# A change to a kernel

A Trainium2 kernel in Tile for eight cores. Each change is traced through the code before it is run; then its result is given, and at the end why.

## The inputs

From the reference program:

~~~python
kernel_name = 'mk_adaln_ffn_d1_seqx_r2_54912a'
_drawn_inputs = setup_float32
def setup_float32(seed: int=0):
    np.random.seed(seed)
    _w = jnp.asarray
    def _rec_inputs():
        import jax
        import jax.numpy as jnp
        _rk = jax.random.key(0)
        x = -7.109e-05 + 0.9999 * jax.random.normal(jax.random.fold_in(_rk, 1), (8, 512, 512), jnp.float32)
        _lenS = 512 - jax.random.randint(jax.random.fold_in(_rk, 7), (8,), 0, max(1, 512 // 4) + 1, jnp.int32)
        _lenS2 = 512 - jax.random.randint(jax.random.fold_in(_rk, 8), (8,), 0, max(1, 512 // 4) + 1, jnp.int32)
        cond_512 = 0.0061147 + 1.02565 * jax.random.normal(jax.random.fold_in(_rk, 11), (8, 256), jnp.float32)
        return (x, cond_512)
    x, cond_512 = _rec_inputs()
    def _L0_cond_setup():
        import jax, jax.numpy as jnp
        import numpy as np
        W_DIM = 256
        CLAMP = 256.0
        key = jax.random.key(0)
        ks = jax.random.split(key, 6)
        B, L, C = (8, 4096, 512)
        return {'x': jax.random.normal(ks[0], (B, L, C), dtype=jnp.float32), 'w': jax.random.normal(ks[1], (B, W_DIM), dtype=jnp.float32), 'weight': jax.random.normal(ks[2], (C, C), dtype=jnp.float32), 'bias': jax.random.normal(ks[3], (C,), dtype=jnp.float32), 'affine_w': jax.random.normal(ks[4], (C, W_DIM), dtype=jnp.float32), 'affine_b': jnp.ones((C,), dtype=jnp.float32)}
    _L0_cond_all = _L0_cond_setup()
    _L0_cond_in = {k: v for k, v in _L0_cond_all.items() if k in ('weight', 'bias', 'affine_w', 'affine_b')}
    del _L0_cond_all
    def _L0_ffn_setup():
        import jax, jax.numpy as jnp
        import numpy as np
        from math import ceil
        CAPACITY_FACTOR = 2.0
        MIN_CAPACITY = 4
        key = jax.random.key(0)
        ks = jax.random.split(key, 4)
        B, S, D, Di, E = (4, 1024, 512, 2048, 8)
        x = jax.random.normal(ks[0], (B, S, D), dtype=jnp.float32)
        Wr = jax.random.normal(ks[1], (D, E), dtype=jnp.float32) * D ** (-0.5)
        W1 = jax.random.normal(ks[2], (E, D, Di), dtype=jnp.float32) * D ** (-0.5)
        b1 = jnp.zeros((E, Di), dtype=jnp.float32)
        W2 = jax.random.normal(ks[3], (E, Di, D), dtype=jnp.float32) * Di ** (-0.5)
        b2 = jnp.zeros((E, D), dtype=jnp.float32)
        return {'x': x, 'Wr': Wr, 'W1': W1, 'b1': b1, 'W2': W2, 'b2': b2}
    _L0_ffn_all = _L0_ffn_setup()
    _L0_ffn_in = {k: v for k, v in _L0_ffn_all.items() if k in ('Wr', 'W1', 'b1', 'W2', 'b2')}
    del _L0_ffn_all
    return {'x': x, 'cond_512': cond_512, 'L0_cond_weight': _L0_cond_in['weight'], 'L0_cond_bias': _L0_cond_in['bias'], 'L0_cond_affine_w': _L0_cond_in['affine_w'], 'L0_cond_affine_b': _L0_cond_in['affine_b'], 'L0_ffn_Wr': _L0_ffn_in['Wr'], 'L0_ffn_W1': _L0_ffn_in['W1'], 'L0_ffn_b1': _L0_ffn_in['b1'], 'L0_ffn_W2': _L0_ffn_in['W2'], 'L0_ffn_b2': _L0_ffn_in['b2']}
def setup_float32(seed=0):
    import zlib
    import numpy as np
    out = dict(_drawn_inputs(seed))
    spreads = {'L0_cond_affine_b': (1.0, 0.2), 'L0_ffn_b1': (0.0, 0.272), 'L0_ffn_b2': (0.0, 0.1)}
    factors = {}
    for name, (base, spread) in spreads.items():
        noise = np.random.default_rng([zlib.crc32(name.encode()), seed]).standard_normal(out[name].shape)
        drawn = base * np.exp(spread * noise) if base else spread * noise
        out[name] = jnp.asarray(drawn.astype(out[name].dtype))
    for name, factor in factors.items():
        out[name] = (out[name] * factor).astype(out[name].dtype)
    return out
def setup_inputs():
    return {k: jnp.asarray(v).astype(jnp.bfloat16) for k, v in setup_float32(0).items()}
~~~

## The kernel

This version passes the check below. Parts that the changes do not touch are left out, as marked.

~~~python
import numpy as np
from concourse import mybir
import concourse.bass as bass
from concourse.libnrt import PhysicalAddress, get_dma_mask_from_physical, logical_to_physical_core_id
RG = [list(range(8))]
BF = mybir.dt.bfloat16
F16 = mybir.dt.float16
F32 = mybir.dt.float32
I16 = mybir.dt.int16
U32 = mybir.dt.uint32
ALU = mybir.AluOpType
ACT = mybir.ActivationFunctionType
AX = mybir.AxisListType
AXES = ("core_a", "core_b", "hbm")
PIECES = ((0, 256), (256, 128), (384, 128))
ROUNDS = 5
BITS = 4
def input_shard_spec():
    return {
        "x": (AXES, None, None),
        "cond_512": (AXES, None),
        "L0_ffn_W1": (AXES, None, None),
        "L0_ffn_b1": (AXES, None),
        "L0_ffn_W2": (AXES, None, None),
        "L0_ffn_b2": (AXES, None),
    }
def _pack(cols):
    out, off, o = [], {}, 0
    for n, a in cols.items():
        off[n] = (o, a.shape[1])
        o += a.shape[1]
        out.append(a)
    return np.concatenate(out, 1), off
def _consts():
    p = np.arange(128)
    f = {}
    f["ident"] = np.eye(128)
    f["rk"] = np.stack([(p % 16 + 1) * 2.0 ** (-BITS * (i + 1)) for i in range(ROUNDS)], 1)
    b = {}
    b["ident"] = np.eye(128)
    h = {}
    h["tri"] = (p[:, None] < p[None, :]) - 8192.0 * np.eye(128)
    h["ones"] = np.ones((128, 128))
    r = np.zeros((128, 16))
    r[p, p % 16] = 1.0
    h["r16"] = r
    fi = np.arange(32)
    h["row"] = p[:, None] * 4 + (fi % 4)[None, :] + 512 * (fi // 4)[None, :] - 2048
    jc = np.tile(np.repeat(np.arange(8) * 128 - 8192, 32), (128, 1))
    return _pack(f), _pack(b), _pack(h), jc.astype(np.int16)
def rows_to_owners(cc, sems, dense, rcv):
    n = 4 // len(rcv)
    rows = dense[:].rearrange("(s p t) d -> s p t d", s=8, p=128)
    for q, r in enumerate(rcv):
        inc = cc.remote_dma_broadcast_einops(
            r.rearrange("p s t d -> p s (t d)"),
            rows[:, :, q * n : (q + 1) * n, :].rearrange("s p t d -> s p (t d)"),
            remote_sem=sems[q], rearrange="R S p f -> S p R f",
        )
        cc.wait_inc(sems[q], inc, acquire=[r])
def to_rank0(tc, cc, sems, sent, fin, oall, order):
    for arm in tc.SwitchCoreId([mybir.EngineType.Pool]):
        rank = arm.logical % 8
        chip = [logical_to_physical_core_id(arm.logical - rank + r, arm.node_id_4, trn_type="TRN2") for r in range(8)]
        reach = [get_dma_mask_from_physical(src, chip[0]) for src in chip]
        masks = [sum(1 << e for e in [e for e in range(16) if m >> e & 1][:8]) for m in reach]
        pa = PhysicalAddress.from_phys(chip[0])
        for q in order:
            cc.remote_dma(
                oall[q][:, rank], fin[:, 2 * q : 2 * q + 2, :], remote_sem=sems[q], pid=pa.pnc, routing_id=pa.rid,
                dma_engine_mask=masks[rank], local_sem=sent,
            )
        cc.wait_inc(sent, 2 * bin(masks[rank]).count("1"), acquire_for_writing=[fin[:]])
        if rank == 0:
            for q in order:
                cc.wait_inc(sems[q], sum(bin(m).count("1") for m in masks), acquire=[oall[q][:]])
def kernel(tc, ins, outs):
    import ml_dtypes
    nc = tc.nc
    out = outs[0]
    (cf_np, cf_off), (cb_np, cb_off), (ch_np, ch_off), jc_np = _consts()
    cf_d = nc.inline_tensor(cf_np.astype(np.float32), name="constf")
    cb_d = nc.inline_tensor(cb_np.astype(ml_dtypes.bfloat16), name="constb")
    ch_d = nc.inline_tensor(ch_np.astype(np.float16), name="consth")
    jc_d = nc.inline_tensor(jc_np, name="constj")
    with (
        tc.sbuf_pool(name="sb", bufs=1) as sb,
        tc.tile_pool(name="dr", bufs=1, space=bass.MemoryType.DRAM) as dr,
    ):
        frctx = tc.tile_pool(name="fr", bufs=1)
        fr = frctx.__enter__()
# ... lines 92 to 100 stand in the diff
        ch = fr.tile([128, ch_np.shape[1]], F16, name="ch")
        cf = fr.tile([128, cf_np.shape[1]], F32, name="cf")
        jc = fr.tile([128, 256], I16, name="jc")
        bcol = sb.tile([128, 4], BF, name="bcol")
        wr = sb.tile([128, 4, 8], BF, name="wr")
        w1 = sb.tile([128, 4, 2048], BF, name="w1", tag="w1rcv")
        w2 = sb.tile([128, 16, 512], BF, name="w2")
        b1 = sb.tile([128, 16], BF, name="b1")
        b2 = sb.tile([128, 512], BF, name="b2")
        def CB(n):
            o, w = cb_off[n]
            return cb[:, o : o + w]
        def CH(n):
            o, w = ch_off[n]
            return ch[:, o : o + w]
# ... lines 116 to 274 stand in the diff
                sown[:], sc[:], remote_sem=cc.sems[0], rearrange="R p S t -> S p R t"
            )
            cc.wait_inc(cc.sems[0], inc, acquire=[sown[:]])
            inc = cc.remote_dma_broadcast_einops(
                yall[:].rearrange("(r p t) d -> r p (t d)", r=8, p=128), yr[:].rearrange("p t d -> p (t d)"),
                remote_sem=cc.sems[1], repeat="R p f -> S R p f",
            )
            cc.wait_inc(cc.sems[1], inc, acquire=[yall[:]])
# ... lines 283 to 292 stand in the diff
            src = so[:, 2 * th_ : 2 * th_ + 2].unsqueeze(3).to_broadcast([128, 2, 8, 16])
            if th_ == 0:
                nc.vector.tensor_copy(out=srp[:], in_=src)
            else:
                nc.scalar.copy(out=srp[:], in_=src)
# ... lines 298 to 304 stand in the diff
        lork = RK[:, 1:2]
        for i in range(ROUNDS):
            cnt = sb.tile([128, 1], F16, name="cnt", tag="cnt", bufs=2)
            jk = fr.tile([128, 512], BF, name="jk")
            nc.vector.tensor_scalar(
                out=jk[:], in0=prf, scalar1=th, scalar2=0.0, op0=ALU.is_ge, op1=ALU.add, accum_out=cnt[:]
            )
            if i > 0:
                lo2 = sb.tile([128, 1], F32, name=f"lo{i}")
                if lo is None:
                    nc.vector.tensor_scalar(out=lo2[:], in0=n[:], scalar1=step, scalar2=None, op0=ALU.mult)
                else:
                    nc.vector.tensor_scalar(out=lo2[:], in0=n[:], scalar1=step, scalar2=lo, op0=ALU.mult, op1=ALU.add)
                lo = lo2[:]
                lk = sb.tile([128, 1], F32, name=f"lk{i}")
                nxt = RK[:, i + 1 : i + 2] if i < ROUNDS - 1 else 2.0 ** (-BITS * ROUNDS)
                nc.vector.tensor_scalar(out=lk[:], in0=lo, scalar1=nxt, scalar2=None, op0=ALU.add)
                lork = lk[:]
            pc = ps.tile([128, 16], F32, name="pc", tag="sm")
            nc.tensor.matmul(pc[:], cnt[:].to_broadcast([128, 128]), CH("r16"), start=True, stop=True)
            warm_pe(3, pw)
            n = sb.tile([128, 1], F32, name=f"n{i}")
            jn = fr.tile([128, 16], F32, name="jn")
            nc.vector.tensor_scalar(
                out=jn[:], in0=pc[:], scalar1=1023.5, scalar2=0.0, op0=ALU.is_ge, op1=ALU.add, accum_out=n[:]
            )
            step = 2.0 ** (-BITS * (i + 1))
            th2 = sb.tile([128, 1], F32, name=f"th{i}")
            nc.vector.tensor_scalar(out=th2[:], in0=n[:], scalar1=step, scalar2=lork, op0=ALU.mult, op1=ALU.add)
            th = th2[:]
        lo2 = sb.tile([128, 1], F32, name="lo_last")
        nc.vector.tensor_scalar(out=lo2[:], in0=n[:], scalar1=step, scalar2=lo, op0=ALU.mult, op1=ALU.add)
        lo = lo2[:]
        mk = fr.tile([128, 64], F16, name="mk")
        nc.vector.tensor_scalar(out=mk[:, 0:32], in0=sv, scalar1=th, scalar2=None, op0=ALU.is_ge)
        nc.vector.scalar_tensor_tensor(
            out=mk[:, 32:64], in0=sv, scalar=lo, in1=mk[:, 0:32], op0=ALU.is_ge, op1=ALU.subtract
        )
        ptot = ps.tile([128, 64], F32, name="ptot", tag="sm")
        ptri = ps.tile([128, 64], F32, name="ptri", tag="sm")
        nc.tensor.matmul(ptot[:], CH("ones"), mk[:], start=True, stop=True)
        nc.tensor.matmul(ptri[:], CH("tri"), mk[:], start=True, stop=True)
        warm_pe(5, pw)
        scn = fr.tile([128, 65], F32, name="scn")
        nc.vector.memset(scn[:, 0:1], 0.0)
        nc.vector.tensor_tensor_scan(
            out=scn[:, 1:65], data0=ptot[:], data1=mk[:], initial=0.0, op0=ALU.add, op1=ALU.bypass
        )
        pos = fr.tile([128, 64], F32, name="pos")
        nc.vector.tensor_tensor(out=pos[:], in0=ptri[:], in1=scn[:, 0:64], op=ALU.add)
        posi = fr.tile([128, 32], I16, name="posi")
        nc.vector.tensor_tensor(out=posi[:], in0=pos[:, 0:32], in1=pos[:, 32:64], op=ALU.min)
        plo = fr.tile([128, 32], I16, name="plo")
        phi = fr.tile([128, 32], I16, name="phi")
        nc.vector.tensor_scalar(out=plo[:], in0=posi[:], scalar1=127, scalar2=None, op0=ALU.bitwise_and)
        nc.vector.tensor_scalar(out=phi[:], in0=posi[:], scalar1=-128, scalar2=None, op0=ALU.bitwise_and)
        ob = fr.tile([128, 8, 32], F16, name="ob")
        obr = fr.tile([128, 8, 32], F16, name="obr")
        oa = fr.tile([128, 128, 32], F16, name="oa")
        pi = ps.tile([128, 8], F32, name="pi", tag="sm")
        def lo_onehot(f0, f1):
            nc.vector.tensor_tensor(
                out=oa[:, :, f0:f1], in0=iot[:, :, f0:f1],
                in1=plo[:, f0:f1].unsqueeze(1).to_broadcast([128, 128, f1 - f0]), op=ALU.is_equal,
            )
        nc.vector.tensor_tensor(
            out=ob[:], in0=jc[:].rearrange("p (j f) -> p j f", f=32),
            in1=phi[:].unsqueeze(1).to_broadcast([128, 8, 32]), op=ALU.is_equal,
        )
        for f0 in range(0, 32, 8):
            lo_onehot(f0, f0 + 8)
            if f0 == 0:
                nc.vector.tensor_tensor(
                    out=obr[:], in0=ob[:], in1=CH("row").unsqueeze(1).to_broadcast([128, 8, 32]), op=ALU.mult
# ... lines 379 to 386 stand in the diff
        man0.__exit__(None, None, None)
        psctx.__exit__(None, None, None)
        frctx.__exit__(None, None, None)
        with (
            tc.tile_pool(name="ps2", bufs=2, space=bass.MemoryType.PSUM, reuse_waits="tile") as ps,
            tc.tile_pool(name="lt", bufs=1, reuse_waits="tile") as lt,
        ):
            man = tc.manual_schedule(
                engines={mybir.EngineType.Pool, mybir.EngineType.PE, mybir.EngineType.DVE}
            )
            man.__enter__()
            ysT = sb.tile([128, 4, 1024], BF, name="ysT")
            hT = lt.tile([128, 16, 1024], BF, name="hT")
            ysels = []
            for j in range(8):
                ysel = sb.tile([128, 512], BF, name=f"ysel{j}")
                ysels.append(ysel)
                nc.gpsimd.indirect_dma_start(
                    out=ysel[:], out_offset=None, in_=yall[:, :],
                    in_offset=bass.IndirectOffsetOnAxis(ap=idx[:, j : j + 1], axis=0),
                )
            G = sb.tile([128, 8], F32, name="G")
            for j in range(8):
                nc.gpsimd.indirect_dma_start(
                    out=G[:, j : j + 1], out_offset=None, in_=stab[:, :],
                    in_offset=bass.IndirectOffsetOnAxis(ap=idx[:, j : j + 1], axis=0),
                )
            b1f = sb.tile([128, 16], F32, name="b1f")
            nc.vector.tensor_copy(out=b1f[:], in_=b1[:])
            def rows_t(j):
                pt = ps.tile([128, 512], BF, name="pt2", tag="tp2")
                for d in range(4):
                    nc.tensor.transpose(
                        pt[:, d * 128 : (d + 1) * 128], ysels[j][:, d * 128 : (d + 1) * 128], CB("ident")
                    )
                nc.vector.tensor_copy(
                    out=ysT[:, :, j * 128 : (j + 1) * 128], in_=pt[:].rearrange("p (d s) -> p d s", d=4)
                )
            def ffn1(s0, sn, m):
                ph = ps.tile([128, 512], F32, name="ph", tag="mm2", bufs=6)
                for d in range(4):
                    nc.tensor.matmul(
                        ph[:, 0:sn], w1[:, d, m * 128 : (m + 1) * 128], ysT[:, d, s0 : s0 + sn],
                        start=(d == 0), stop=(d == 3),
                    )
                nc.scalar.activation(
                    out=hT[:, m, s0 : s0 + sn], in_=ph[:, 0:sn], func=ACT.Gelu, bias=b1f[:, m : m + 1]
                )
            rows_t(0)
            for m in range(16):
                ffn1(0, 128, m)
                if m in (2, 6, 10):
                    rows_t({2: 1, 6: 2, 10: 3}[m])
            for m in range(16):
                ffn1(128, 384, m)
                if m < 4:
                    rows_t(4 + m)
            nc.gpsimd.tensor_copy(out=w2[:, 0, 0:1], in_=ysels[7][:, 0:1])
            nc.sync.dma_start(out=w2[:], in_=ins["L0_ffn_W2"][0].rearrange("(t p) c -> p t c", p=128))
            zero = sb.tile([128, 512], BF, name="zero")
            nc.gpsimd.tensor_copy(out=zero[:, 0:1], in_=ysels[7][:, 0:1])
            nc.gpsimd.memset(zero[:], 0.0)
            dense = [dr.tile([4096, n], BF, name=f"dense{i}") for i, (_, n) in enumerate(PIECES)]
            for i, (_, n) in enumerate(PIECES):
                nc.sync.dma_start(
                    out=dense[i][:].rearrange("(p a b) d -> p a (b d)", p=128, b=512 // n),
                    in_=zero[:].unsqueeze(1).to_broadcast([128, 32 * n // 512, 512]),
                )
            oall = [[lt.tile([128, 8, 2, 256], BF, name=f"oall{h}_{q}") for q in range(2)] for h in range(2)]
            for o in oall[0] + oall[1]:
                nc.gpsimd.memset(o[:], 0.0)
            for m in range(16):
                ffn1(512, 512, m)
            gb2 = lt.tile([128, 8, 512], BF, name="gb2")
            for j in range(8):
                nc.vector.tensor_scalar(out=gb2[:, j, :], in0=b2[:], scalar1=G[:, j : j + 1], scalar2=None, op0=ALU.mult)
            rcv0 = sb.tile([128, 2, 8, 2, 256], BF, name="rcv0", tag="w1rcv")
            rcv = [
                [rcv0[:, q] for q in range(2)],
                [lt.tile([128, 8, 4, 128], BF, name="rcv1")],
# ... lines 467 to 470 left out
            def ffn2(i, j):
                c0, n = PIECES[i]
                po = ps.tile([128, 256], F32, name="po", tag="mm2", bufs=6)
# ... lines 474 to 478 left out
                ct = lt.tile([128, n], BF, name="ct", tag=f"ct{n}", bufs=8 if n == 256 else 16)
                nc.vector.scalar_tensor_tensor(
                    out=ct[:], in0=po[:, 0:n], scalar=G[:, j : j + 1], in1=gb2[:, j, c0 : c0 + n],
                    op0=ALU.mult, op1=ALU.add,
                )
                s = nc.gpsimd.indirect_dma_start(
                    out=dense[i][:, :], out_offset=bass.IndirectOffsetOnAxis(ap=idx[:, j : j + 1], axis=0),
                    in_=ct[:], in_offset=None,
                )
                for q in scat[i]:
                    tc.declare_no_dep(s.ins, q.ins, reason="rows of different slots are different rows")
                scat[i].append(s)
            def views(i, q):
# ... lines 492 to 494 left out
                return rcv[i][q][:], xn[:, ts, c0 : c0 + n], fin[c0 // 256][:, ts, c0 % 256 : c0 % 256 + n], [nt, n]
            def sum_pe(i, q):
                r, x, f, (nt, n) = views(i, q)
                pf = ps.tile([128, 512], F32, name="pf", tag="mm2", bufs=6)
                pv = pf[:, 0 : nt * n].rearrange("p (t d) -> p t d", t=nt)
                nc.tensor.matmul(pv, CB("ident"), x, start=True, stop=False)
                mms = []
                for k in range(8):
                    mms.append(nc.tensor.matmul(pv, CB("ident"), r[:, k], start=False, stop=(k == 7)))
                nc.scalar.copy(out=f, in_=pv)
                return mms[0], mms[-1]
            def sum_dve(i, q):
                r, x, f, (nt, n) = views(i, q)
                acc = lt.tile([128, nt, n], F32, name="acc", tag="acc", bufs=2)
                nc.vector.tensor_tensor(out=acc[:], in0=x, in1=r[:, 0], op=ALU.add)
                yield
                for k in range(1, 7):
                    nc.vector.tensor_tensor(out=acc[:], in0=acc[:], in1=r[:, k], op=ALU.add)
                    yield
                nc.vector.tensor_tensor(out=f, in0=acc[:], in1=r[:, 7], op=ALU.add)
                yield
            def store(h, order, after=None):
                for t in order:
# ... lines 518 to 521 left out
                    if after is not None:
                        tc.add_manual_dep(
                            st.ins, after.ins.name,
                            mybir.DependencyInfo(mybir.DependencyClass.Sync, mybir.DependencyReason.DATA),
                            reason="the last exchange goes first on the DMA engines",
# ... lines 527 to 532 left out
            ):
# ... lines 534 to 556 left out
                for _ in sum_dve(1, 0):
                    pass
                pw = ps.tile([128, 512], F32, name="pw", tag="mm2", bufs=6)
                for k in range(16):
                    nc.tensor.matmul(pw[:], CB("ident"), w2[:, k % 16, :], start=True, stop=True)
                first, _ = sum_pe(2, 0)
                store(0, (0,), first)
                _, last = sum_pe(2, 1)
                store(0, (1,), last)
# ... lines 566 to 568 left out
~~~

## The check

Each version is built for the chip and then run in the instruction-level simulator with its race detector on. The run must end, and the outputs must be finite and agree with the reference within bounds. A version can fail by a data race, a semaphore race, a deadlock, NaN or inf, wrong values, a read of memory that it has not written, or a refusal by the build. The simulator fills memory that was never written with NaN and refuses most reads of bytes that still belong to an earlier tile. Tile gives a tile its slot at its first write; tiles of one tag take their slots in the order in which the code first writes them, while other ready work may be reordered; a deadlock over slots is found when the kernel is built.

## Change 1, to the kernel above

~~~diff
--- before.py
+++ after.py
@@ -92,9 +92,8 @@
         psctx = tc.tile_pool(name="ps", bufs=2, space=bass.MemoryType.PSUM)
         ps = psctx.__enter__()
         aff = fr.tile([128, 4, 256], BF, name="aff")
-        condc = sb.tile([128, 2], BF, name="condc")
+        condb = fr.tile([128, 256], BF, name="condb")
         affb = fr.tile([128, 4], BF, name="affb")
-        affr = fr.tile([1, 512], BF, name="affr")
         wn = fr.tile([128, 4, 512], BF, name="wn")
         xn = sb.tile([128, 4, 512], BF, name="xn")
         cb = sb.tile([128, cb_np.shape[1]], BF, name="cb")
@@ -116,159 +115,208 @@
         def CF(n):
             o, w = cf_off[n]
             return cf[:, o : o + w]
+        w1v = ins["L0_ffn_W1"][0].rearrange("(t p) c -> p t c", p=128)
         with nc.allow_non_contiguous_dma(reason="small column loads"):
-            nc.scalar.dma_start(out=condc[:], in_=ins["cond_512"][0].rearrange("(k p) -> p k", p=128))
-            nc.sync.dma_start(out=cb[:], in_=cb_d[:])
-            nc.sync.dma_start(out=aff[:], in_=ins["L0_cond_affine_w"].rearrange("(t p) c -> p t c", p=128))
-            nc.scalar.dma_start(out=affr[:], in_=ins["L0_cond_affine_b"].rearrange("(o c) -> o c", o=1))
-            nc.scalar.dma_start(out=affb[:], in_=ins["L0_cond_affine_b"].rearrange("(t p) -> p t", p=128))
-            nc.sync.dma_start(out=wn[:], in_=ins["L0_cond_weight"].rearrange("(t p) c -> p t c", p=128))
-            nc.sync.dma_start(out=xn[:], in_=ins["x"][0].rearrange("(t p) c -> p t c", p=128))
-            nc.scalar.dma_start(out=bcol[:], in_=ins["L0_cond_bias"].rearrange("(t p) -> p t", p=128))
-            nc.scalar.dma_start(out=wr[:], in_=ins["L0_ffn_Wr"].rearrange("(t p) e -> p t e", p=128))
+            affv = ins["L0_cond_affine_w"].rearrange("(t p) c -> p t c", p=128)
+            wnv = ins["L0_cond_weight"].rearrange("(t p) c -> p t c", p=128)
+            xnv = ins["x"][0].rearrange("(t p) c -> p t c", p=128)
+            nc.sync.dma_start(out=condb[:], in_=ins["cond_512"][0:1, :].to_broadcast([128, 256]))
+            for h in range(2):
+                nc.sync.dma_start(out=aff[:, 2 * h : 2 * h + 2, :], in_=affv[:, 2 * h : 2 * h + 2, :])
+            for h in range(2):
+                nc.sync.dma_start(out=wn[:, :, h * 256 : h * 256 + 256], in_=wnv[:, :, h * 256 : h * 256 + 256])
+            for h in range(2):
+                nc.sync.dma_start(out=xn[:, :, h * 256 : h * 256 + 256], in_=xnv[:, :, h * 256 : h * 256 + 256])
+            nc.gpsimd.dma_start(out=cb[:], in_=cb_d[:])
+            nc.gpsimd.dma_start(out=affb[:], in_=ins["L0_cond_affine_b"].rearrange("(t p) -> p t", p=128))
+            nc.sync.dma_start(out=wr[:], in_=ins["L0_ffn_Wr"].rearrange("(t p) e -> p t e", p=128))
+            nc.sync.dma_start(out=bcol[:], in_=ins["L0_cond_bias"].rearrange("(t p) -> p t", p=128))
             nc.sync.dma_start(out=cf[:], in_=cf_d[:])
             nc.sync.dma_start(out=ch[:], in_=ch_d[:])
             nc.sync.dma_start(out=jc[:], in_=jc_d[:])
             nc.sync.dma_start(out=b1[:], in_=ins["L0_ffn_b1"][0].rearrange("(t p) -> p t", p=128))
             nc.sync.dma_start(out=b2[:], in_=ins["L0_ffn_b2"][0:1, :].to_broadcast([128, 512]))
-            nc.sync.dma_start(out=w1[:], in_=ins["L0_ffn_W1"][0].rearrange("(t p) c -> p t c", p=128))
+            nc.sync.dma_start(out=w1[:, :, 0:1024], in_=w1v[:, :, 0:1024])
         def warm_pe(n, acc):
             for _ in range(n):
                 nc.tensor.matmul(acc[:], CB("ident"), xn[:, 0, :], start=True, stop=True)
-        one16 = fr.tile([1, 128], BF, name="one16")
-        nc.vector.memset(one16[:], 16.0)
+        man0 = tc.manual_schedule(
+            engines={mybir.EngineType.PE, mybir.EngineType.DVE, mybir.EngineType.Activation}
+        )
+        man0.__enter__()
+        dz = fr.tile([128, 512], BF, name="dz")
+        nc.vector.memset(dz[:], 0.0)
         mhalf = fr.tile([128, 4], F32, name="mhalf")
         nc.vector.memset(mhalf[:], -0.5)
-        iot = fr.tile([128, 128, 32], I16, name="iot")
-        nc.gpsimd.iota(iot[:], pattern=[[1, 128], [0, 32]], base=0, channel_multiplier=0)
+        ones = fr.tile([128, 128], F32, name="ones")
+        nc.vector.memset(ones[:], 1.0)
+        eps = fr.tile([1, 4], F32, name="eps")
+        nc.vector.memset(eps[:], 1e-8)
         warm = fr.tile([128, 1], F32, name="warm")
         nc.scalar.activation(out=warm[:], in_=mhalf[:, 0:1], func=ACT.Exp)
-        pa = ps.tile([128, 2, 512], BF, name="pa", tag="tp")
-        for k in range(2):
-            for c in range(4):
-                nc.tensor.transpose(pa[:, k, c * 128 : (c + 1) * 128], aff[:, c, k * 128 : (k + 1) * 128], CB("ident"))
-        affT = fr.tile([128, 2, 512], BF, name="affT")
-        nc.vector.tensor_copy(out=affT[:, 0, :], in_=pa[:, 0, :])
-        nc.scalar.copy(out=affT[:, 1, :], in_=pa[:, 1, :])
-        psr = ps.tile([128, 512], F32, name="psr", tag="mm")
-        for k in range(2):
-            nc.tensor.matmul(
-                psr[:], condc[:, k : k + 1].to_broadcast([128, 128]), affT[:, k, :], start=(k == 0), stop=False
-            )
-        nc.tensor.matmul(psr[:], one16[:], affr[:], start=False, stop=True)
-        psc = ps.tile([128, 4], F32, name="psc", tag="sm")
+        pz = ps.tile([128, 512], F32, name="pz", tag="mm", bufs=4)
+        def spin(n):
+            for _ in range(n):
+                nc.tensor.matmul(pz[:], dz[:, 0:128], dz[:], start=True, stop=True)
+        spin(8)
+        sacc = fr.tile([128, 4], F32, name="sacc")
+        jst = fr.tile([128, 256], BF, name="jst")
         for c in range(4):
-            for k in range(2):
-                nc.tensor.matmul(
-                    psc[:, c : c + 1], affT[:, k, c * 128 : (c + 1) * 128], condc[:, k : k + 1],
-                    start=(k == 0), stop=(k == 1),
-                )
+            nc.vector.scalar_tensor_tensor(
+                out=jst[:], in0=aff[:, c, :], scalar=1.0, in1=condb[:], op0=ALU.mult, op1=ALU.mult,
+                accum_out=sacc[:, c : c + 1],
+            )
         sty = sb.tile([128, 4], F32, name="sty")
-        nc.vector.scalar_tensor_tensor(out=sty[:], in0=psc[:], scalar=1.0 / 16.0, in1=affb[:], op0=ALU.mult, op1=ALU.add)
+        nc.vector.scalar_tensor_tensor(
+            out=sty[:], in0=sacc[:], scalar=1.0 / 16.0, in1=affb[:], op0=ALU.mult, op1=ALU.add
+        )
         biasf = sb.tile([128, 4], F32, name="biasf")
         nc.gpsimd.tensor_copy(out=biasf[:], in_=bcol[:])
-        ss = sb.tile([128, 4], F32, name="ss")
-        jsq = fr.tile([128, 512], BF, name="jsq")
-        for o in range(4):
-            ws = fr.tile([128, 512], F32, name="ws", tag="ws", bufs=2)
-            nc.vector.scalar_tensor_tensor(
-                out=ws[:], in0=wn[:, o, :], scalar=1.0 / 16.0, in1=psr[:], op0=ALU.mult, op1=ALU.mult
-            )
-            nc.scalar.activation(out=jsq[:], in_=ws[:], func=ACT.Square, accum_out=ss[:, o : o + 1])
-        dco = sb.tile([128, 4], F32, name="dco")
-        nc.vector.tensor_scalar(out=ss[:], in0=ss[:], scalar1=1e-8, scalar2=None, op0=ALU.add)
-        nc.gpsimd.tensor_tensor(out=dco[:], in0=ss[:], in1=mhalf[:], op=ALU.pow)
+        nwr = fr.tile([128, 4, 8], BF, name="nwr")
+        nc.gpsimd.tensor_scalar(out=nwr[:], in0=wr[:], scalar1=-1.0, scalar2=None, op0=ALU.mult)
         wT = fr.tile([128, 4, 512], BF, name="wT")
         xT = fr.tile([128, 4, 512], BF, name="xT")
-        for c in range(4):
+        sq = fr.tile([128, 4, 512], F32, name="sq")
+        pw_ = [None, None]
+        pss = ps.tile([128, 4], F32, name="pss", tag="sm")
+        pl = ps.tile([128, 4, 8], F32, name="pl", tag="sm")
+        def w_tr(c):
+            if c % 2 == 0:
+                pw_[c // 2] = ps.tile([128, 2, 512], BF, name=f"pwt{c}", tag="mm", bufs=4)
+            for o in range(4):
+                nc.tensor.transpose(
+                    pw_[c // 2][:, c % 2, o * 128 : (o + 1) * 128], wn[:, o, c * 128 : (c + 1) * 128], CB("ident")
+                )
+        def w_ev(c):
+            src = pw_[c // 2][:, c % 2, :]
+            nc.vector.tensor_scalar(out=wT[:, c, :], in0=src, scalar1=sty[:, c : c + 1], scalar2=None, op0=ALU.mult)
+            nc.scalar.activation(out=sq[:, c, :], in_=src, func=ACT.Square, scale=sty[:, c : c + 1])
+        def x_tr(c):
             pt = ps.tile([128, 512], BF, name="pt", tag="tp")
             for t in range(4):
                 nc.tensor.transpose(pt[:, t * 128 : (t + 1) * 128], xn[:, t, c * 128 : (c + 1) * 128], CB("ident"))
-            if c % 2:
-                nc.scalar.copy(out=xT[:, c, :], in_=pt[:])
-            else:
-                nc.vector.tensor_copy(out=xT[:, c, :], in_=pt[:])
-        for c in range(4):
+            nc.vector.tensor_copy(out=xT[:, c, :], in_=pt[:])
+        def ss_mm(c):
+            for o in range(4):
+                nc.tensor.matmul(
+                    pss[:, o : o + 1], sq[:, c, o * 128 : (o + 1) * 128], ones[:, 0:1], start=False, stop=(c == 3)
+                )
+        py = [None] * 4
+        def y_mm(o, cs):
+            if py[o] is None:
+                py[o] = ps.tile([128, 512], F32, name=f"py{o}", tag="mm", bufs=4)
+            for c in cs:
+                nc.tensor.matmul(py[o][:], wT[:, c, o * 128 : (o + 1) * 128], xT[:, c, :], start=(c == 0), stop=(c == 3))
+        w_tr(0)
+        w_tr(1)
+        nc.tensor.matmul(pss[:], ones[0:1, :], eps[:], start=True, stop=False)
+        w_ev(0)
+        w_ev(1)
+        w_tr(2)
+        w_tr(3)
+        w_ev(2)
+        ss_mm(0)
+        x_tr(0)
+        x_tr(1)
+        w_ev(3)
+        ss_mm(1)
+        ss_mm(2)
+        x_tr(2)
+        x_tr(3)
+        ss_mm(3)
+        dco = sb.tile([128, 4], F32, name="dco")
+        nc.gpsimd.tensor_tensor(out=dco[:], in0=pss[:], in1=mhalf[:], op=ALU.pow)
+        y_mm(0, range(4))
+        y_mm(1, range(4))
+        wd = fr.tile([128, 2, 4, 8], BF, name="wd")
+        wdf = fr.tile([128, 4, 8], F32, name="wdf")
+        dbc = dco[:].unsqueeze(2).to_broadcast([128, 4, 8])
+        nc.vector.tensor_tensor(out=wd[:, 0], in0=wr[:], in1=dbc, op=ALU.mult)
+        nc.vector.tensor_tensor(out=wdf[:], in0=wr[:], in1=dbc, op=ALU.mult)
+        nc.vector.tensor_tensor(out=wd[:, 1], in0=wdf[:], in1=wd[:, 0], op=ALU.subtract)
+        zb = fr.tile([128, 4, 512], BF, name="zb")
+        yT = fr.tile([128, 4, 512], BF, name="yT")
+        def z_ev(o):
+            nc.scalar.activation(
+                out=zb[:, o, :], in_=py[o][:], func=ACT.Identity, scale=dco[:, o : o + 1], bias=biasf[:, o : o + 1]
+            )
+        def clip(o):
+            nc.vector.tensor_scalar(
+                out=yT[:, o, :], in0=zb[:, o, :], scalar1=256.0, scalar2=-256.0, op0=ALU.min, op1=ALU.max
+            )
+        def pe_mm(src, w, o, last=False):
+            for t in range(4):
+                nc.tensor.matmul(
+                    pl[:, t, :], src[:, o, t * 128 : (t + 1) * 128], w[:, o, :], start=False, stop=(last and t == 3)
+                )
+        pA = ps.tile([128, 4, 8], F32, name="pA", tag="sm")
+        nc.tensor.matmul(pA[:].rearrange("p c e -> p (c e)"), dz[:, 0:128], dz[:, 0:32], start=True, stop=False)
+        for o in range(4):
+            nc.tensor.matmul(
+                pl[:], bcol[:, o : o + 1].to_broadcast([128, 128]), wr[:, o : o + 1, :].to_broadcast([128, 4, 8]),
+                start=(o == 0), stop=False,
+            )
+        y_mm(2, range(4))
+        for k in range(2):
+            for c in range(4):
+                for o in range(4):
+                    nc.tensor.matmul(
+                        pA[:, c, :], wn[:, o, c * 128 : (c + 1) * 128], wd[:, k, o, :],
+                        start=False, stop=(k == 1 and c == 3 and o == 3),
+                    )
+        z_ev(0)
+        z_ev(1)
+        clip(0)
+        y_mm(3, range(4))
+        af = fr.tile([128, 4, 8], F32, name="af")
+        A = fr.tile([128, 2, 4, 8], BF, name="A")
+        sbc = sty[:].unsqueeze(2).to_broadcast([128, 4, 8])
+        nc.vector.tensor_tensor(out=A[:, 0], in0=pA[:], in1=sbc, op=ALU.mult)
+        nc.vector.tensor_tensor(out=af[:], in0=pA[:], in1=sbc, op=ALU.mult)
+        nc.vector.tensor_tensor(out=A[:, 1], in0=af[:], in1=A[:, 0], op=ALU.subtract)
+        clip(1)
+        z_ev(2)
+        clip(2)
+        z_ev(3)
+        pe_mm(zb, nwr, 0)
+        pe_mm(yT, wr, 0)
+        for k in range(2):
+            for c in range(4):
+                pe_mm(xT, A[:, k], c)
+        pe_mm(zb, nwr, 1)
+        pe_mm(yT, wr, 1)
+        pe_mm(zb, nwr, 2)
+        pe_mm(yT, wr, 2)
+        clip(3)
+        pe_mm(zb, nwr, 3)
+        pe_mm(yT, wr, 3, last=True)
+        lg = fr.tile([128, 4, 8], F32, name="lg")
+        mx = fr.tile([128, 4], F32, name="mx")
+        ex = fr.tile([128, 4, 8], F32, name="ex")
+        sm = fr.tile([128, 4], F32, name="sm_")
+        sc = sb.tile([128, 8, 4], F32, name="sc")
+        sown = sb.tile([128, 8, 4], F32, name="sown")
+        yr = fr.tile([128, 4, 512], BF, name="yr")
+        def yr_tr(t):
             pt = ps.tile([128, 512], BF, name="pt", tag="tp")
             for o in range(4):
-                nc.tensor.transpose(pt[:, o * 128 : (o + 1) * 128], wn[:, o, c * 128 : (c + 1) * 128], CB("ident"))
-            if c % 2:
-                nc.scalar.activation(out=wT[:, c, :], in_=pt[:], func=ACT.Identity, scale=sty[:, c : c + 1])
-            else:
-                nc.vector.tensor_scalar(
-                    out=wT[:, c, :], in0=pt[:], scalar1=sty[:, c : c + 1], scalar2=None, op0=ALU.mult
-                )
-        wd = fr.tile([128, 4, 16], BF, name="wd")
-        wdf = fr.tile([128, 4, 8], F32, name="wdf")
-        dbc = dco[:].unsqueeze(2).to_broadcast([128, 4, 8])
-        nc.vector.tensor_tensor(out=wdf[:], in0=wr[:], in1=dbc, op=ALU.mult)
-        nc.vector.tensor_copy(out=wd[:, :, 0:8], in_=wdf[:])
-        nc.vector.tensor_tensor(out=wd[:, :, 8:16], in0=wdf[:], in1=wd[:, :, 0:8], op=ALU.subtract)
-        pA = ps.tile([128, 4, 16], F32, name="pA", tag="sm")
-        for c in range(4):
-            for o in range(4):
-                nc.tensor.matmul(pA[:, c, :], wn[:, o, c * 128 : (c + 1) * 128], wd[:, o, :], start=(o == 0), stop=(o == 3))
-        pb = ps.tile([128, 8], F32, name="pb", tag="sm")
-        for o in range(4):
-            nc.tensor.matmul(pb[:], bcol[:, o : o + 1].to_broadcast([128, 128]), wr[:, o, :], start=(o == 0), stop=(o == 3))
-        brow = fr.tile([128, 8], F32, name="brow")
-        nc.scalar.copy(out=brow[:], in_=pb[:])
-        alo = fr.tile([128, 4, 8], F32, name="alo")
-        af = fr.tile([128, 4, 8], F32, name="af")
-        A = fr.tile([128, 4, 16], BF, name="A")
-        sbc = sty[:].unsqueeze(2).to_broadcast([128, 4, 8])
-        nc.vector.tensor_copy(out=alo[:], in_=pA[:, :, 8:16])
-        nc.vector.tensor_tensor(out=af[:], in0=pA[:, :, 0:8], in1=alo[:], op=ALU.add)
-        nc.vector.tensor_tensor(out=af[:], in0=af[:], in1=sbc, op=ALU.mult)
-        nc.vector.tensor_copy(out=A[:, :, 0:8], in_=af[:])
-        nc.vector.tensor_tensor(out=A[:, :, 8:16], in0=af[:], in1=A[:, :, 0:8], op=ALU.subtract)
-        pl = ps.tile([128, 4, 16], F32, name="pl", tag="sm")
-        for t in range(4):
-            for c in range(4):
-                nc.tensor.matmul(pl[:, t, :], xT[:, c, t * 128 : (t + 1) * 128], A[:, c, :], start=(c == 0), stop=(c == 3))
-        lg = fr.tile([128, 4, 8], F32, name="lg")
-        nc.vector.tensor_tensor(
-            out=lg[:], in0=pl[:, :, 0:8], in1=brow[:].unsqueeze(1).to_broadcast([128, 4, 8]), op=ALU.add
-        )
-        nc.vector.tensor_tensor(out=lg[:], in0=lg[:], in1=pl[:, :, 8:16], op=ALU.add)
-        yT = fr.tile([128, 4, 512], BF, name="yT")
-        exc = fr.tile([128, 4, 512], BF, name="exc")
-        for o in range(4):
-            py = ps.tile([128, 512], F32, name="py", tag="mm")
-            for c in range(4):
-                nc.tensor.matmul(py[:], wT[:, c, o * 128 : (o + 1) * 128], xT[:, c, :], start=(c == 0), stop=(c == 3))
-            zb = fr.tile([128, 512], BF, name="zb", tag="zb", bufs=2)
-            nc.scalar.activation(
-                out=zb[:], in_=py[:], func=ACT.Identity, scale=dco[:, o : o + 1], bias=biasf[:, o : o + 1]
-            )
-            nc.vector.tensor_scalar(
-                out=yT[:, o, :], in0=zb[:], scalar1=256.0, scalar2=-256.0, op0=ALU.min, op1=ALU.max
-            )
-            nc.vector.tensor_tensor(out=exc[:, o, :], in0=zb[:], in1=yT[:, o, :], op=ALU.subtract)
-        pe = ps.tile([128, 4, 8], F32, name="pe", tag="sm")
-        for t in range(4):
-            for o in range(4):
-                nc.tensor.matmul(pe[:, t, :], exc[:, o, t * 128 : (t + 1) * 128], wr[:, o, :], start=(o == 0), stop=(o == 3))
-        nc.vector.tensor_tensor(out=lg[:], in0=lg[:], in1=pe[:], op=ALU.subtract)
-        mx = fr.tile([128, 4], F32, name="mx")
-        nc.vector.tensor_reduce(out=mx[:], in_=lg[:], axis=AX.X, op=ALU.max)
-        nc.vector.tensor_tensor(out=lg[:], in0=lg[:], in1=mx[:].unsqueeze(2).to_broadcast([128, 4, 8]), op=ALU.subtract)
-        ex = fr.tile([128, 4, 8], F32, name="ex")
+                nc.tensor.transpose(pt[:, o * 128 : (o + 1) * 128], yT[:, o, t * 128 : (t + 1) * 128], CB("ident"))
+            return pt
+        nc.vector.tensor_reduce(out=mx[:], in_=pl[:], axis=AX.X, op=ALU.max)
+        nc.vector.tensor_tensor(out=lg[:], in0=pl[:], in1=mx[:].unsqueeze(2).to_broadcast([128, 4, 8]), op=ALU.subtract)
         nc.scalar.activation(out=ex[:], in_=lg[:], func=ACT.Exp)
-        sm = fr.tile([128, 4], F32, name="sm_")
         nc.vector.tensor_reduce(out=sm[:], in_=ex[:], axis=AX.X, op=ALU.add)
         nc.vector.reciprocal(out=sm[:], in_=sm[:])
-        sc = sb.tile([128, 8, 4], F32, name="sc")
         nc.vector.tensor_tensor(
             out=sc[:].rearrange("p e t -> p t e"), in0=ex[:], in1=sm[:].unsqueeze(2).to_broadcast([128, 4, 8]), op=ALU.mult
         )
-        sown = sb.tile([128, 8, 4], F32, name="sown")
-        yr = fr.tile([128, 4, 512], BF, name="yr")
-        for t in range(4):
-            pt = ps.tile([128, 512], BF, name="pt", tag="tp")
-            for o in range(4):
-                nc.tensor.transpose(pt[:, o * 128 : (o + 1) * 128], yT[:, o, t * 128 : (t + 1) * 128], CB("ident"))
-            nc.scalar.copy(out=yr[:, t, :], in_=pt[:])
+        nc.scalar.copy(out=yr[:, 0, :], in_=yr_tr(0)[:])
+        nc.scalar.copy(out=yr[:, 1, :], in_=yr_tr(1)[:])
+        nc.vector.tensor_copy(out=yr[:, 2, :], in_=yr_tr(2)[:])
+        nc.vector.tensor_copy(out=yr[:, 3, :], in_=yr_tr(3)[:])
+        spin(10)
+        iot = fr.tile([128, 128, 32], I16, name="iot")
+        nc.gpsimd.iota(iot[:], pattern=[[1, 128], [0, 32]], base=0, channel_multiplier=0)
         yall = dr.tile([4096, 512], BF, name="yall")
         with tc.collective(replica_groups=RG, shared_outs=[sown[:], yall[:]], sems=2, stream="a") as cc:
             inc = cc.remote_dma_broadcast_einops(
@@ -283,10 +331,9 @@
         stab = dr.tile([4096, 1], F32, name="stab")
         with nc.allow_non_contiguous_dma(reason="four scores at a time"):
             nc.sync.dma_start(out=stab[:].rearrange("(b p t) o -> p b (t o)", b=8, p=128), in_=sown[:])
-        man0 = tc.manual_schedule(engines={mybir.EngineType.PE, mybir.EngineType.DVE})
-        man0.__enter__()
+        nc.sync.dma_start(out=w1[:, :, 1024:2048], in_=w1v[:, :, 1024:2048])
         sv = sown[:].rearrange("p r t -> p (r t)")
-        pr = ps.tile([128, 4, 128], F32, name="pr", tag="pr", bufs=1)
+        pr = ps.tile([128, 4, 128], F32, name="pr", tag="mm", bufs=4)
         so = sown[:].rearrange("p b t -> p t b")
         for th_ in range(2):
             srp = fr.tile([128, 2, 8, 16], F32, name=f"srp{th_}")
@@ -298,7 +345,7 @@
             for t in range(2):
                 nc.tensor.transpose(pr[:, th_ * 2 + t, :], srp[:, t].rearrange("p g r -> p (g r)"), CF("ident"))
         prf = pr[:].rearrange("p a b -> p (a b)")
-        pw = ps.tile([128, 512], F32, name="pw", tag="mm")
+        pw = ps.tile([128, 512], F32, name="pw", tag="mm", bufs=4)
         RK = CF("rk")
         th = RK[:, 0:1]
         lo = None
@@ -379,8 +426,6 @@
                 )
             for f in range(f0, f0 + 8):
                 nc.tensor.matmul(pi[:], oa[:, :, f], obr[:, :, f], start=(f == 0), stop=(f == 31))
-            if f0 < 24:
-                warm_pe(1, pw)
         idx = sb.tile([128, 8], U32, name="idx")
         nc.vector.tensor_scalar(out=idx[:], in0=pi[:], scalar1=2048.0, scalar2=None, op0=ALU.add)
         warm_pe(11, pw)
~~~

### Trace

1. The hunks in diff order.
 - Hunk 1: `condc` becomes `condb` [128, 256] BF in `fr`; `affr` goes.
 - Hunk 2, loads: `aff`, `wn` and `xn` are split into halves, `cb` and `affb` move to `nc.gpsimd`, and `w1` loads columns 0:1024 only.
 - Hunk 2, setup: `man0` opens early for PE, DVE and Activation. New tiles are `dz`, `ones`, `eps`, and PSUM tile `pz` (tag "mm", bufs=4).
 - Hunk 2, style: `sacc` and `sty` come from DVE products; `affT`, `psr` and `psc` go. `nwr` is new on Pool.
 - Hunk 2, norm: `sq`, PSUM tile `pss` (tag "sm"), `ss_mm`; `dco` is now computed from `pss`; `ss`, `ws` and `jsq` go.
 - Hunk 2, logits: `wd` and `A` become hi/lo planes, `pA` and `pl` are in tag "sm", `py` in "mm"; `exc` and `pe` go. `iot` moves down.
 - Hunk 3: the late `man0` opening goes; `w1[:, :, 1024:2048]` loads there; `pr` moves to tag "mm".
 - Hunk 4: `pw` gets bufs=4. Hunk 5: a `warm_pe(1, pw)` goes.

2. Loads. `condb` is filled from `ins["cond_512"][0:1, :].to_broadcast([128, 256])`. The repeat is on the source side only, so each destination element is named once. `aff` halves 0:2 and 2:4 cover all four blocks; `wn` and `xn` column halves 0:256 and 256:512 cover 512. `w1` gets 0:1024 first and 1024:2048 after the exchange. `ffn1` reads `w1[:, d, m * 128 : ...]` for m = 0..15, so columns 1024 and up are read from m = 8. Both writes are tracked on the same tile and precede those reads in the code. No byte is left unwritten.

3. Style. For c = 0, `in0=aff[:, c, :]` and `in1=condb[:]` are both [128, 256] in SBUF, and `accum_out=sacc[:, 0:1]` is F32. At c = 3 column 3 is written, so all four columns precede the `sty` read. `affb` comes from its own DMA. The per-partition dot product of row c·128+p with cond replaces the two-step matmul. It is the same quantity, divided by 16 and with `affb` added.

4. PSUM banks. Tags at this point are "tp" with 2, "mm" with 4 and "sm" with 2, which is 8 banks of 2 KiB, exactly the eight per partition. "pr" with its own bank is gone, so the total fits.

5. Does tag "sm" cycle? Its first writes run: `pss` at the `eps` matmul, `pA` at the `dz` matmul, `pl` at the `bcol` matmuls. `pl` is third and needs the bank of `pss`, whose last reader is the `dco` instruction, earlier in the code. `pA` does not wait on `pl`. No cycle is closed there.

6. Tag "mm": `pz`, `pwt0`, `pwt2`, `py0`, `py1`, `py2`, `py3`, `pr`, `pw`. `pz` is used again by `spin(10)` after the `yr_tr` transposes, so it stays live across `py1`. If a later tile takes any free slot, `py1` takes that of `pwt0` (last read in `w_ev(1)`), `py2` that of `pwt2`, and `py3` that of `py0` after `z_ev(0)`, which is written before `y_mm(3, range(4))`. If slots went strictly round, `py1` would need the slot of `pz`, released only by a later PE instruction in manual order, a cycle. Tile allocates from a pool of free slots, which favours the first reading. This remains a possible second fault only.

7. Accumulation into `pss`. The opening matmul `nc.tensor.matmul(pss[:], ones[0:1, :], eps[:], start=True, stop=False)` has K = 1, M = 128, N = 4 and writes 1e-8 to all four columns. It sets the bits for those columns. `ss_mm(c)` then adds with `start=False`; for c = 0, o = 0, the stationary operand is `sq[:, 0, 0:128]` and the moving one is `ones[:, 0:1]`, giving sums of squares per output row. Column o of partition p is row o·128+p, matching the old layout of `ss`. The value is right.

8. Who reads `pss`? The line is `nc.gpsimd.tensor_tensor(out=dco[:], in0=pss[:], in1=mhalf[:], op=ALU.pow)`. `pss` is declared `ps.tile([128, 4], F32, name="pss", tag="sm")`, and `ps` is the pool opened with `space=bass.MemoryType.PSUM`. The old line had `in0=ss[:]` with `ss` from `sb`, an SBUF tile. So the new operand puts PSUM under a Pool instruction.

9. Is that operand legal, or could it be moved to another engine? The Trainium skill's page "PSUM — Partial Sum Buffer" states that GpSimd cannot touch PSUM at all: it has no read or write port there, and a GpSimd op with a PSUM operand fails the compiler's verifier. The call names `nc.gpsimd` explicitly, not `nc.any`, so the engine is fixed. No copy of `pss` into SBUF stands between. The instruction is emitted unconditionally, once. This is a fault on every schedule.

10. Remaining Pool compute instructions in the diff: `biasf` from `bcol` and `nwr` from `wr` are SBUF to SBUF, and `iota` writes SBUF. Only the `dco` line breaks the rule.

11. Logits. `pl` opens with `start=(o == 0)` on all 32 columns, and all later writes use `start=False` in that bank. `pA` opens with a zero matmul from `dz` over its 32 columns, and adds wd hi and lo planes. `pe_mm(zb, nwr, o)` and `pe_mm(yT, wr, o)` give minus z plus clipped z, the old `exc` correction. The algebra matches; no separate group reopens the bank.

12. Operand shapes after that: `wr[:, o : o + 1, :].to_broadcast([128, 4, 8])` widens a size-1 dimension, and `A[:, k]` is [128, 4, 8] indexed by c. `lg` subtracts `mx` from `pl` with one PSUM input. These are legal. Removing one `warm_pe` deletes only writes to `pw` that feed no result.

13. Weighing: the certain fault is the Pool read of `pss`, which needs no run to be met, because the operand is refused while the kernel is built. The slot question of step 6 is only possible, and would be settled after the instruction is created. Forecast: the build refuses the kernel at the `dco` line.

Verdict before the run: the build refuses it (chance of passing: 3 in 100).

### Result

The version was refused by the build.

~~~text
ValueError: I-243 (InstTensorTensor): ins[0], tensor 'pss_173', is in PSUM, which the Pool engine (nc.gpsimd) cannot read or write, and the compiler refuses it. Issue this instruction on nc.vector or nc.scalar, or give it a tensor in SBUF
~~~

## Why change 1 failed

Another version passed the same check. Against the failing version:

~~~diff
--- before.py
+++ after.py
@@ -199,7 +199,7 @@
         def ss_mm(c):
             for o in range(4):
                 nc.tensor.matmul(
-                    pss[:, o : o + 1], sq[:, c, o * 128 : (o + 1) * 128], ones[:, 0:1], start=False, stop=(c == 3)
+                    pss[:, o : o + 1], sq[:, c, o * 128 : (o + 1) * 128], ones[:, 0:1], start=False, stop=(c == 3 and o == 3)
                 )
         py = [None] * 4
         def y_mm(o, cs):
@@ -225,7 +225,9 @@
         x_tr(3)
         ss_mm(3)
         dco = sb.tile([128, 4], F32, name="dco")
-        nc.gpsimd.tensor_tensor(out=dco[:], in0=pss[:], in1=mhalf[:], op=ALU.pow)
+        ss = fr.tile([128, 4], F32, name="ss")
+        nc.vector.tensor_copy(out=ss[:], in_=pss[:])
+        nc.gpsimd.tensor_tensor(out=dco[:], in0=ss[:], in1=mhalf[:], op=ALU.pow)
         y_mm(0, range(4))
         y_mm(1, range(4))
         wd = fr.tile([128, 2, 4, 8], BF, name="wd")
~~~

The message names `ins[0]`, tensor `pss_173`, of an `InstTensorTensor` on Pool. The line is `nc.gpsimd.tensor_tensor(out=dco[:], in0=pss[:], in1=mhalf[:], op=ALU.pow)`. `pss` comes from `ps.tile([128, 4], F32, name="pss", tag="sm")`, and `ps` is the pool opened with `space=bass.MemoryType.PSUM`.

Before the change the same `pow` read `ss`, an `sb` tile in SBUF that ScalarE filled through `accum_out`. The change moved the sum of squares onto matmuls, whose output lies in PSUM, and kept the `pow` on `nc.gpsimd`. The engine is named outright, so nothing can move the instruction elsewhere, and the build stops at that operand.

The deciding rule is in the message and in the Trainium skill's PSUM page: GpSimd has no access to PSUM.

The repair adds `ss = fr.tile([128, 4], F32, name="ss")` and `nc.vector.tensor_copy(out=ss[:], in_=pss[:])`, so VectorE reads PSUM and Pool reads SBUF. That cures the cause. The other hunk sets `stop` in `ss_mm` only on the group's last matmul; the message does not concern it.

On a chip. The build refuses this version, so no program exists and nothing reaches a chip.

The trace in hindsight. Steps 8 and 9 decided it: PSUM pool, fixed Pool engine, no copy between. Step 4 holds: "tp" 2, "mm" 4 and "sm" 2 make 8 banks. Step 5 holds too: the `eps` matmul writes `pss`, then the `dz` matmul `pA`, then the `bcol` matmuls `pl`. Step 6's doubt about "mm" slots rested on a guess about Tile; the repair's printed hunks leave those tiles alone and that version passed, so no such cycle exists there.

To carry over. When a reduction moves from an SBUF accumulator to matmuls, check the engine of each instruction that reads the result: one left on `nc.gpsimd` needs a VectorE or ScalarE copy into SBUF first.
